# A change to a kernel

A Trainium2 kernel in raw Bass. Each change is traced through the code before it is run; then its result is given, and at the end why.

## The inputs

From the reference program:

~~~python
kernel_name = 'mk_flamingo_gated_d4_seqx_r8_09cd13'
~~~

The reference program's inputs, by name, type and shape:

~~~text
x: float32 [8, 256, 128]
ctx_1024: float32 [8, 64, 128]
mask_Bx1xSxS2_ff0: float32 [8, 1, 256, 64]
g_xattn: float32 [4]
g_ffn: float32 [4]
L0_xattn_Wq: float32 [128, 128]
L0_xattn_bq: float32 [128]
L0_xattn_Wkv: float32 [128, 256]
L0_xattn_bkv: float32 [256]
L0_xattn_Wo: float32 [128, 128]
L0_xattn_bo: float32 [128]
L0_ffn_expert_sel: float32 [16, 128]
L0_ffn_keys: float32 [16, 128, 32]
L0_ffn_values: float32 [16, 32, 128]
L0_ffn_route_scale: float32 [1]
L1_xattn_Wq: float32 [128, 128]
L1_xattn_Wk: float32 [128, 128]
L1_xattn_Wv: float32 [128, 128]
L1_xattn_gate: float32 [1, 16, 1, 1]
L1_xattn_ln_g: float32 [128]
L1_xattn_ln_b: float32 [128]
L1_xattn_Wp: float32 [128, 128]
L1_xattn_bp: float32 [128]
L1_ffn_router_w: float32 [128, 8]
L1_ffn_w1: float32 [8, 128, 352]
L1_ffn_v1: float32 [8, 128, 352]
L1_ffn_w2: float32 [8, 352, 128]
L1_ffn_bias: float32 [128]
L2_xattn_Wq: float32 [128, 128]
L2_xattn_bq: float32 [128]
L2_xattn_Wk: float32 [128, 128]
L2_xattn_bk: float32 [128]
L2_xattn_Wv: float32 [128, 128]
L2_xattn_bv: float32 [128]
L2_xattn_Wo: float32 [128, 128]
L2_xattn_bo: float32 [128]
L2_ffn_w_gate: int32 [384, 128]
L2_ffn_w_up: int32 [384, 128]
L2_ffn_w_down: int32 [128, 384]
L3_xattn_Wq: float32 [128, 512]
L3_xattn_Wk: float32 [128, 512]
L3_xattn_Wv: float32 [128, 512]
L3_xattn_Wo: float32 [512, 128]
L3_xattn_bo: float32 [128]
L3_ffn_gate_w: float32 [128, 8]
L3_ffn_gate_bias: float32 [8]
L3_ffn_w_gate: float32 [8, 128, 64]
L3_ffn_w_up: float32 [8, 128, 64]
L3_ffn_w_down: float32 [8, 64, 128]
L3_ffn_sw_gate: float32 [128, 128]
L3_ffn_sw_up: float32 [128, 128]
L3_ffn_sw_down: float32 [128, 128]
~~~

## The kernel

This version passes the check below. Parts that the changes do not touch are left out, as marked.

~~~python
from contextlib import ExitStack
import concourse.bass as bass
from concourse import mybir
F32 = mybir.dt.float32
F32R = mybir.dt.float32r
BF16 = mybir.dt.bfloat16
I32 = mybir.dt.int32
ALU = mybir.AluOpType
ACT = mybir.ActivationFunctionType
AX_X = mybir.AxisListType.X
P = 128
B, S, D, S2 = 8, 256, 128, 64
NT = B * S // P
LN_EPS = 1e-5
H, HD = 16, 8
NG, GH = 4, 4
# ... lines 17 to 23 left out
TOK = 512
NI = B * S // TOK
# ... lines 26 to 38 left out
def settled(eng, sem):
    eng.sem_inc(sem["settled"], 1)
class Program:
    def __init__(self, nc, ctx, ins, out):
        self.nc, self.ins, self.out = nc, ins, out
        self.ctx = ctx
        sb = self.sb
        self.x = sb("x", [P, NT, D], F32)
        self.const = sb("const", [P, NCONST], F32)
        self.ctx_t2 = sb("ctx_t2", [P, B, 2, S2], F32)
# ... lines 49 to 54 left out
        self.st6 = sb("st6", [P, NT, 6], F32)
        self.eps = sb("eps", [P, NT], F32)
# ... lines 57 to 62 stand in the diff
        self.nsem += 1
        return self.nc.alloc_semaphore(name=f"s{self.nsem}_{name}")
    def sems(self, *names):
        return {name: self.sem(name) for name in names}
# ... lines 67 to 69 left out
    def id(self, n=P):
# ... lines 71 to 73 left out
def setup(pr):
    nc, ins = pr.nc, pr.ins
    with nc.cleanup_on_exit(), ExitStack() as scope:
# ... lines 77 to 79 left out
        turn = pr.bank[0]
        with nc.Block() as block:
            @block.sync
            def _(sp):
                sp.dma_start(pr.const[:], ins["const"]).then_inc(const_in, 16)
                sp.dma_start(tmp[:], ins["ctx_1024"].rearrange("(a b) s d -> (b s) a d", b=2)).then_inc(ctx_in, 16)
                xv = ins["x"].rearrange("b (t p) d -> p (b t) d", p=P)
                for h in range(2):
                    sp.dma_start(pr.x[:, 8 * h:8 * h + 8], xv[:, 8 * h:8 * h + 8]).then_inc(x_in, 16)
# ... lines 89 to 94 stand in the diff
                        (w[:, 1, 0], ins["L1_xattn_Wq"]), (w[:, 1, 1], ins["L1_xattn_Wk"]),
                        (w[:, 1, 2], ins["L1_xattn_Wv"]), (w[:, 1, 3], ins["L1_xattn_Wp"]),
# ... lines 97 to 102 stand in the diff
            def _(pe):
                pe.wait_ge(const_in, 16)
# ... lines 105 to 163 left out
FIRST_2 = (
    ("p_bias",), ("p_const",), ("p_moments", 0), ("p_wx", 1), ("p_bias_c",), ("p_zero",), ("mask_in", 0), ("p_wx", 0), ("p_kc", 0), ("scale", 0),
    ("mask", 0), ("keys", 0, 0), ("p_bo",), ("turn", 0), ("p_kc", 1), ("keys", 0, 1), ("proj", 0, 0), ("p_moments", 1), ("p_kc", 2), ("p_kc", 3),
    ("scores", 0, 0, 0), ("proj", 0, 1), ("p_vc", 0), ("keys", 0, 2), ("keys", 0, 3), ("scores", 0, 1, 0), ("maxima", 0, 0), ("p_vc", 1),
    ("proj", 0, 2),
# ... lines 169 to 175 stand in the diff
    nc, ins = pr.nc, pr.ins
    gated = own_keys
    n = f"L{layer}"
    NS = 5 if own_keys else 1
    U = NG * NS
    MASK_SCALE = -1e9 / scale
    with nc.cleanup_on_exit(), ExitStack() as scope:
        def sb(name, shape, dt=F32):
            return scope.enter_context(nc.sbuf_tensor(f"{n}_{name}", shape, dt))
        wf = sb("wf", [P, 4, D]) if gated else None
        wx = sb("wx", [P, 4, NG * P], F32R)
        kc_all = sb("kc_all", [P, NG, B, S2], F32R)
        kc = sb("kc", [P, NG, GH, S2], F32R)
# ... lines 189 to 195 stand in the diff
        bo = sb("bo", [P, D])
# ... lines 197 to 199 left out
        rstd = sb("rstd", [P, NT])
        xn = sb("xn", [P, 2, D])
        xt_hi = sb("xt_hi", [P, S], F32R)
        xt_lo = sb("xt_lo", [P, S], F32R)
# ... lines 204 to 241 left out
        sem = pr.sems("bias_dma", "bias_in", "bo_in", "gate_in", "mask_dma", "settled", "wf_turned", "wf_ready", "bias_spread", "bias_turned", "bias_ready", "wx_set",
                     "wx_ready", "kc_sum", "kc_hi", "kc_split", "vc_sum", "vc_kept", "vg_weights", "vg_sum", "vg_kept", "gate_tanh", "mx_zero", "pool_set",
                     "bo_gated", "ones_set", "const_set", "stats", "moments", "var_eps",
                     "rstd", "xn_ready", "xn_turned", "xt_hi", "xt_lo", "proj_done", "proj_hi", "qk_split", "kc_ready",
                     "sc_done", "sc_taken", "m_ready", "m_turned", "m_hi", "hq_ready", "m_split", "st_done", "exp_done", "v_proj",
                     "v_ready", "v_spread", "vc_ready", "pv_done", "ot_taken", "o_turned", "rc_ready", "o_norm", "o_stats", "o_moments", "o_round",
# ... lines 248 to 252 left out
        b_proj, b_turn, b_sc, b_st, b_mt, b_o = (pr.bank[0], pr.bank[1], pr.bank[2:4], pr.bank[4:6], pr.bank[6], pr.bank[7])
# ... lines 254 to 262 left out
        def passes(eng, does):
            for step, *at in first:
                if step in does:
                    does[step](*at)
            for v in range(-2, B + 3):
                for step, db, *at in table:
                    if step in does and 0 <= v + db < B and (step, v + db, *at) not in first:
                        does[step](v + db, *at)
        with nc.Block() as block:
            @block.sync
# ... lines 273 to 282 stand in the diff
                        sp.dma_start(bias_row[0:1, :, :].rearrange("a r d -> a (r d)")[:, at:at + m],
                                     ins[name].rearrange("(a n) -> a n", a=1)).then_inc(sem["bias_in"], 16)
                        at += m
                if gated:
                    sp.dma_start(gate_row[:], ins["L1_xattn_gate"].rearrange("a h b c -> (a h b c)").partition_broadcast(P)).then_inc(sem["gate_in"], 16)
# ... lines 288 to 293 stand in the diff
                                 ins["L0_ffn_values"].rearrange("(c e) h v -> (e h) c v", e=4)).then_inc(sem["w0_in"], 16)
                if own_keys:
                    def expert(e):
                        dst = raw[:, 0]
                        es = bass.ds(e, 1)
                        sp.dma_start(dst[:, 0:352].unsqueeze(1), ins["L1_ffn_w1"][es].rearrange("e p f -> p e f")).then_inc(sem["stage_in"], 16)
                        sp.dma_start(dst[:, 352:704].unsqueeze(1), ins["L1_ffn_v1"][es].rearrange("e p f -> p e f")).then_inc(sem["stage_in"], 16)
                        sp.dma_start(dst[:, 704:960].rearrange("p (e k v) -> p e k v", e=1, k=2),
                                     ins["L1_ffn_w2"][es, 0:256].rearrange("e (k p) v -> p e k v", p=P)).then_inc(sem["stage_in"], 16)
                        sp.dma_start(dst[0:96, 960:1088].unsqueeze(1), ins["L1_ffn_w2"][es, 256:352].rearrange("e p v -> p e v")).then_inc(sem["stage_in"], 16)
# ... lines 304 to 308 left out
            def _(pool):
                def p_moments(k):
                    cols = (slice(0, 2), slice(2, NT))[k]
                    pool.wait_ge(sem["moments"], k + 1)
                    pool.tensor_tensor(ve[:, cols], mv[:, cols, 1], pr.eps[:, cols], ALU.add).then_inc(sem["var_eps"], 1)
                    pool.wait_ge(sem["var_eps"], k + 1)
                    pool.tensor_tensor(rstd[:, cols], ve[:, cols], pr.neg_half[:, cols], ALU.pow).then_inc(sem["rstd"], 1)
# ... lines 316 to 343 left out
                def keys(b, g):
# ... lines 345 to 349 left out
                def values(b):
# ... lines 351 to 353 left out
                    src = vc_all[:, bass.ds(b, 1)].rearrange("p e (a s d) -> p (e a) s d", s=2, d=HD)
# ... lines 355 to 358 left out
                def spread(b):
                    values(b)
                    if own_keys:
# ... lines 362 to 364 left out
                        dst = vs[:].rearrange("p k (a s) c -> p k a (s c)", s=2)
                        for kt in range(2):
                            for s in range(2):
                                src = v_own[:, kt].rearrange("p (a s d) -> p a s d", s=2, d=HD)[:, :, s]
# ... lines 369 to 410 left out
            def _(pe):
                def p_wf():
                    if gated:
                        for i in range(4):
                            last = pe.transpose(b_sc[0][:, i * P:(i + 1) * P], w_raw[i], pr.id())
# ... lines 416 to 422 stand in the diff
                        pe.wait_ge(sem["wx_ready"], 2)
                    need(pe, sem["kc_split"], g - 1)
                    cols = slice(g * P, (g + 1) * P)
                    bank = b_st[g % 2]
                    pe.matmul(bank[:], wx[:, 2, cols], pr.ctx_hi[:], start=True, stop=False)
                    pe.matmul(bank[:], wx[:, 2, cols], pr.ctx_lo[:], start=False, stop=False)
                    pe.matmul(bank[:], wx[:, 3, cols], pr.ctx_hi[:], start=False, stop=True).then_inc(sem["kc_sum"], 1)
# ... lines 430 to 434 left out
                            pe.wait_ge(sem["bias_in"], 16 * {0: 3, 2: 4}[layer])
# ... lines 436 to 456 left out
                    need(pe, sem["xt_lo"], b)
# ... lines 458 to 467 left out
                def proj(b, g):
                    pe.wait_ge(sem["xt_lo"], b + 1)
# ... lines 470 to 472 left out
                    cols = slice(g * P, (g + 1) * P)
# ... lines 474 to 479 left out
                def scores(b, g, i):
# ... lines 481 to 501 left out
                def maxima(b, g):
# ... lines 503 to 512 left out
                def weights(b, g, i):
# ... lines 514 to 540 left out
                def values(b):
                    if own_keys:
                        need(pe, sem["x_done"], b - 1)
                        pe.wait_ge(sem["xt_lo"], b + 1)
# ... lines 545 to 547 left out
                def pv(b, o, i):
# ... lines 549 to 574 left out
                        pe.wait_ge(sem["xt_lo"], B)
# ... lines 576 to 578 left out
                        pe.wait_ge(sem["xt_lo"], b + 3)
# ... lines 580 to 670 left out
            def _(dve):
# ... lines 672 to 675 left out
                    last.then_inc(sem["moments"], 1)
# ... lines 677 to 693 left out
                def p_wx(i):
# ... lines 695 to 699 left out
                    if gated:
                        src, hi, lo = src[:, :, 0:3], hi[:, :, 0:3], lo[:, :, 0:3]
# ... lines 702 to 729 left out
                    dve.wait_ge(sem["rstd"], 1 if b == 0 else 2)
# ... lines 731 to 737 left out
                    dve.tensor_tensor(xt_lo[:], b_turn[:, 0:S], xt_hi[:].bitcast(F32), ALU.subtract).then_inc(sem["xt_lo"], 1)
# ... lines 739 to 744 left out
                def proj(b, g):
# ... lines 746 to 751 left out
                def scores(b, g, i):
# ... lines 753 to 755 left out
                    bank = b_sc[(at + i) % 2][:]
# ... lines 757 to 769 left out
                    dst = mx[:, g % 2].rearrange("p t j c -> p (t j) c")[:, :, at_row:at_row + 2]
# ... lines 771 to 776 left out
                def maxima(b, g):
# ... lines 778 to 820 left out
def attention3(pr):
    nc, ins = pr.nc, pr.ins
    scale = HD3 ** -0.5
    NC = 4
# ... lines 825 to 837 stand in the diff
        vb = sb("vb", [P, NC, 2, HD3])
        sel3 = sb("sel3", [P, NC, P], F32R)
# ... lines 840 to 842 left out
        rstd = sb("rstd", [P, NT])
        xn = sb("xn", [P, 2, D])
        xt_hi = sb("xt_hi", [P, S], F32R)
        xt_lo = sb("xt_lo", [P, S], F32R)
# ... lines 847 to 851 left out
        pt = sb("pt", [P, NC, S])
        rs = sb("rs", [P, S])
        hr = sb("hr", [P, S])
        rb = sb("rb", [P, 2, 512])
# ... lines 856 to 862 stand in the diff
        b_q, b_turn, b_sc, b_sum, b_st, b_o = (pr.bank[0], pr.bank[1], (pr.bank[2], pr.bank[6]), pr.bank[3], pr.bank[4:6], (pr.bank[7], pr.bank[3]))
        b_mt = b_sc[0]
        tg = pr.gates[:, 3:4]
        def passes(eng, does):
            for v in range(-2, B + 3):
                for step, db, *at in STEPS_3:
                    if step in does and 0 <= v + db < B:
                        does[step](v + db, *at)
# ... lines 871 to 880 stand in the diff
                for a, name in ((1536, "L3_ffn_sw_gate"), (1664, "L3_ffn_sw_up"), (1792, "L3_ffn_sw_down")):
                    sp.dma_start(raw3[:, a:a + P], ins[name]).then_inc(sem["w3_in"], 16)
            @block.gpsimd
            def _(pool):
                pool.wait_ge(sem["moments"], 1)
                pool.tensor_tensor(ve[:], mv[:, :, 1], pr.eps[:], ALU.add).then_inc(sem["var_eps"], 1)
                pool.wait_ge(sem["var_eps"], 1)
                pool.tensor_tensor(rstd[:], ve[:], pr.neg_half[:], ALU.pow).then_inc(sem["rstd"], 1)
# ... lines 889 to 898 stand in the diff
                    pool.tensor_tensor(xb, xb, bo[:].unsqueeze(1).to_broadcast([P, 2, D]), ALU.add).then_inc(sem["x_bias"], 1)
                def keys(b, h):
                    need(pool, sem["st_done"], b * 2 + (h - 1))
                    pairs = slice(2 * h, 2 * h + 2)
# ... lines 903 to 906 left out
                def split(b):
                    if isinstance(b, int) and b == 0:
                        pool.wait_ge(sem["w3_in"], 96)
                        pool.tensor_copy(pr.big_hi[:, 1152:1152 + 1920], raw3[:]).then_inc(sem["w3_hi"], 1)
                        pool.wait_ge(sem["w3_hi"], 1)
# ... lines 912 to 917 stand in the diff
                                                  pr.c("half")[:, s:s + 1].unsqueeze(2).to_broadcast([P, NC, HD3]), ALU.mult)
                    last.then_inc(sem["vb_ready"], 1)
                    split(b)
# ... lines 921 to 935 stand in the diff
                    pe.wait_ge(sem["xn_ready"], b + 1)
                    need(pe, sem["xt_lo"], b)
# ... lines 938 to 941 left out
                def proj(b, h):
                    pe.wait_ge(sem["xt_lo"], b + 1)
                    need(pe, sem["q_taken"], b * 2 + h)
                    for e in range(2):
                        cols = slice((2 * h + e) * P, (2 * h + e + 1) * P)
                        o = b_q[:, e * S:(e + 1) * S]
                        pe.matmul(o, wq_hi[:, cols], xt_hi[:], start=True, stop=False)
# ... lines 949 to 954 stand in the diff
                    if t == 0:
# ... lines 956 to 962 left out
                def maxima(b):
# ... lines 964 to 967 left out
                def weights(b, h):
# ... lines 969 to 976 left out
                def sums(b):
# ... lines 978 to 982 left out
                def pv(b, h):
# ... lines 984 to 993 left out
                def divide(b, h):
# ... lines 995 to 998 left out
                def y(b):
                    pe.wait_ge(sem["o_taken"], b * 2 + 2)
# ... lines 1001 to 1028 stand in the diff
                    act.copy(q[:, 2 * h:2 * h + 2].rearrange("p c s -> p (c s)"), b_q[:]).then_inc(sem["q_taken"], 1)
                def maxima(b):
                    act.wait_ge(sem["m_turned"], b + 1)
                    need(act, sem["m_split"], b)
                    act.activation(hm[:].bitcast(F32R), b_mt[:, 0:S], ACT.Copy, scale=pr.c("a16")).then_inc(sem["m_hi"], 1)
                def weights(b, h):
                    need(act, sem["o_done"], b * 2 + (h - 1))
                    act.wait_ge(sem["st_done"], b * 2 + h + 1)
                    act.activation(pt[:, 2 * h:2 * h + 2].rearrange("p c s -> p (c s)"), b_st[h][:], ACT.Exp, scale=scale).then_inc(sem["exp_done"], 1)
                def parts(b):
                    act.wait_ge(sem["r_ready"], b + 1)
                    need(act, sem["r_split"], b)
                    act.activation(hr[:].bitcast(F32R), rs[:], ACT.Copy, scale=pr.c("a16")).then_inc(sem["r_hi"], 1)
                def divide(b, h):
# ... lines 1043 to 1061 stand in the diff
                    need(dve, sem["xn_turned"], b)
                    for t in range(2):
                        tile = bass.ds(b * 2 + t, 1)
                        last = dve.tensor_scalar(xn[:, t:t + 1], pr.x[:, tile], mv[:, tile, 0], rstd[:, tile], ALU.subtract, ALU.mult)
                    last.then_inc(sem["xn_ready"], 1)
                def turn(b):
                    dve.wait_ge(sem["xt_hi"], b + 1)
                    need(dve, sem["q_done"], b * 2)
                    dve.tensor_tensor(xt_lo[:], b_turn[:, 0:S], xt_hi[:].bitcast(F32), ALU.subtract).then_inc(sem["xt_lo"], 1)
                def scores(b, t):
# ... lines 1072 to 1080 left out
                def maxima(b):
# ... lines 1082 to 1084 left out
                def sums(b):
# ... lines 1086 to 1088 left out
                def parts(b):
# ... lines 1090 to 1092 left out
                def divide(b, h):
# ... lines 1094 to 1104 left out
def ffn(pr, layer):
    nc, ins = pr.nc, pr.ins
# ... lines 1107 to 1109 left out
    E = {0: E0, 1: E1, 2: 0, 3: E3}[layer]
# ... lines 1111 to 1114 left out
    T = TOK // P
# ... lines 1116 to 1142 left out
    with nc.cleanup_on_exit(), ExitStack() as scope:
        def sb(name, shape, dt=F32):
            return scope.enter_context(nc.sbuf_tensor(f"{n}_{name}", shape, dt))
        mv = sb("mv", [P, NT, 2])
        ve = sb("ve", [P, NT])
        rstd = sb("rstd", [P, NT])
        xn = sb("xn", [P, T, D])
        xt_hi = sb("xt_hi", [P, NI, TOK], F32R)
        xt_lo = sb("xt_lo", [P, NI, TOK], F32R)
# ... lines 1152 to 1176 left out
        if layer == 0:
            sel_rows = sb("sel_rows", [E0, D])
# ... lines 1179 to 1185 stand in the diff
            gtop = sb("gtop", [P, T, 8])
            gwant = sb("gwant", [P, T, 8])
            gleft = sb("gleft", [P, T, NG3 + 8 - 2])
        sem = pr.sems("mask_dma", "loaded", "prep_pe", "prep_act", "prep_dve", "settled", "stats", "moments", "var_eps", "rstd", "xn_ready", "xn_turned",
# ... lines 1190 to 1195 left out
        b_y, b_turn = pr.bank[5], pr.bank[7]
        tg = pr.gates[:, 4 + layer:5 + layer]
        hi, lo = pr.big_hi, pr.big_lo
# ... lines 1199 to 1202 left out
        PREP_DVE = {0: 5, 1: 4, 2: 6, 3: 6}[layer]
        PREP_ACT = {0: 0, 1: 0, 2: 3, 3: 0}[layer]
        LOADED = 16 * {0: 2, 1: 2, 2: 3, 3: 2}[layer]
# ... lines 1206 to 1236 left out
        def passes(eng, does):
            def run(steps):
                for step, *at in steps:
                    if step in does:
                        does[step](*at)
            first = front(0)
            run([("moments", 0)] + first[0] + [("moments", 1)] + first[1] + [("moments", 2)])
            for stage in first[2:]:
                run(stage)
            run([("moments", 3)])
            run(order(0))
            for i in range(1, NI):
                run(order(i))
            run(flush)
        with nc.Block() as block:
            @block.sync
            def _(sp):
                if layer == 0:
                    loads = ((sel_rows[:], ins["L0_ffn_expert_sel"]), (extra[:, 0:1], ins["L0_ffn_route_scale"].partition_broadcast(P)))
# ... lines 1256 to 1264 stand in the diff
                    sp.dma_start(dst, src).then_inc(sem["loaded"], 16)
                if layer == 1:
                    for h in range(2):
                        sp.dma_start(pr.mask2[:, :, h], ins["mask_Bx1xSxS2_ff0"].rearrange("b a (t p) s -> p (b a t) s", p=P)).then_inc(sem["mask_dma"], 16)
                    sp.wait_ge(sem["mask_dma"], 32)
            @block.gpsimd
            def _(pool):
                def moments(i):
                    cols = slice(i * T, i * T + T)
                    pool.wait_ge(sem["moments"], i + 1)
                    pool.tensor_tensor(ve[:, cols], mv[:, cols, 1], pr.eps[:, cols], ALU.add).then_inc(sem["var_eps"], 1)
                    pool.wait_ge(sem["var_eps"], i + 1)
                    pool.tensor_tensor(rstd[:, cols], ve[:, cols], pr.neg_half[:, cols], ALU.pow).then_inc(sem["rstd"], 1)
# ... lines 1278 to 1286 left out
                    pool.tensor_tensor(h[0:m, r], h[0:m, r], gb[0:m, gate_slot(c)], ALU.mult).then_inc(sem["h_done"], 1)
# ... lines 1288 to 1294 stand in the diff
                    for m in range(3):
                        pe.wait_ge(sem["prep_dve"], m + 1)
# ... lines 1297 to 1303 stand in the diff
                        need(pe, sem["gts_ready"], i)
                    else:
                        need(pe, sem["x_done"], i)
                        need(pe, sem["xt_lo"], i)
# ... lines 1308 to 1312 left out
                    pe.wait_ge(sem["xt_lo"], i + 1)
# ... lines 1314 to 1322 left out
                def up(i, c):
                    m = rows(c)
                    first, second, _down = weights_at(c)
# ... lines 1326 to 1331 stand in the diff
                        pe.matmul(bank[0:m], hi[:, at:at + m], xl, start=False, stop=False)
                        last = pe.matmul(bank[0:m], lo[:, at:at + m], xh, start=False, stop=True)
# ... lines 1334 to 1357 left out
                        pe.wait_ge(sem["xt_lo"], i + 2)
# ... lines 1359 to 1367 left out
            def _(act):
                if layer == 2:
                    for m in range(3):
                        act.wait_ge(sem["prep_pe"], m + 1)
                        act.copy(hi[:, m * 384:(m + 1) * 384], pr.bank[m][:, 0:384]).then_inc(sem["prep_act"], 1)
                if layer == 1:
                    act.wait_ge(sem["loaded"], LOADED)
# ... lines 1375 to 1380 left out
                def logits(i):
                    scores = b_turn[:, 0:T * E].rearrange("p (t e) -> p t e", e=E)
# ... lines 1383 to 1419 left out
            def _(dve):
                count = [0]
                def prep(ins_):
                    count[0] += 1
                    ins_.then_inc(sem["prep_dve"], 1)
                    dve.wait_ge(sem["prep_dve"], count[0])
                def moments(i):
                    for tile in range(i * T, i * T + T):
                        last = dve.bn_stats(pr.st6[:, tile], pr.x[:, tile])
                    last.then_inc(sem["stats"], 1)
                    dve.wait_ge(sem["stats"], i + 1)
                    settled(dve, sem)
                    for tile in range(i * T, i * T + T):
                        last = dve.bn_aggr(mv[:, tile], pr.st6[:, tile])
# ... lines 1434 to 1446 stand in the diff
                    prep(dve.memset(want[:], SENTINEL))
                    prep(dve.tensor_copy(sel[:], pr.c({0: "self0", 1: "e8", 3: "self3"}[layer])))
                    dve.wait_ge(sem["loaded"], LOADED)
                if layer == 0:
                    dve.wait_ge(sem["prep_pe"], 1)
                    prep(dve.tensor_copy(router[:], b_turn[:, 0:E0]))
# ... lines 1453 to 1460 stand in the diff
                    dve.wait_ge(sem["rstd"], i + 1)
                    for t in range(T):
# ... lines 1463 to 1468 stand in the diff
                    dve.tensor_tensor(xt_lo[:, at].rearrange("p a t -> p (a t)"), b_turn[:],
                                      xt_hi[:, at].rearrange("p a t -> p (a t)").bitcast(F32), ALU.subtract).then_inc(sem["xt_lo"], 1)
                def logits(i):
# ... lines 1472 to 1489 left out
                    if layer == 1:
                        scores = b_turn[:, 0:T * E].rearrange("p (t e) -> p t e", e=E)
# ... lines 1492 to 1561 left out
def ffn_wide(pr, layer):
    nc, ins = pr.nc, pr.ins
    n_ = f"L{layer}f"
    C = {0: 4, 3: 5}[layer]
    E = {0: E0, 3: E3}[layer]
# ... lines 1567 to 1571 left out
    T = TOK // P
# ... lines 1573 to 1586 left out
    with nc.cleanup_on_exit(), ExitStack() as scope:
        def sb(name, shape, dt=F32):
            return scope.enter_context(nc.sbuf_tensor(f"{n_}_{name}", shape, dt))
        mv = sb("mv", [P, NT, 2])
        ve = sb("ve", [P, NT])
        rstd = sb("rstd", [P, NT])
        xn = sb("xn", [P, 2, T, D])
        xt_hi = sb("xt_hi", [P, NI, TOK], F32R)
        xt_lo = sb("xt_lo", [P, NI, TOK], F32R)
# ... lines 1596 to 1625 left out
        sem = pr.sems("loaded", "prep_pe", "prep_dve", "settled", "stats", "moments", "var_eps", "rstd", "xn_ready", "gx_zero", "xn_turned",
                      "xt_raw", "xt_hi", "xt_lo", "logits_done", "logits_exp", "routed", "gates_turned", "gates_hi",
                      "gts_ready", "up_done", "gate_done", "act_done", "half_done", "h_done", "gate_copied", "hi_done", "lo_dve", "lo_pool",
                      "down_done", "yt_ready", "y_turned", "x_done")
# ... lines 1630 to 1637 left out
        b_turn = pr.bank[7]
        tg = pr.gates[:, 4 + layer:5 + layer]
        hi, lo = pr.big_hi, pr.big_lo
        NROUTE = {0: 20, 3: 30}[layer]
        PREP_DVE = {0: 4, 3: 5}[layer]
# ... lines 1643 to 1666 left out
        def passes(eng, does):
            def run(steps):
                for step, at in steps:
                    if step in does:
                        does[step](at)
            run(first)
            for n in range(N):
                run(order(n))
            run(flush)
        with nc.Block() as block:
# ... lines 1677 to 1683 left out
                    sp.dma_start(dst, src).then_inc(sem["loaded"], 16)
# ... lines 1685 to 1688 left out
                    pool.wait_ge(sem["moments"], i + 1)
                    pool.tensor_tensor(ve[:, cols], mv[:, cols, 1], pr.eps[:, cols], ALU.add).then_inc(sem["var_eps"], 1)
                    pool.wait_ge(sem["var_eps"], i + 1)
                    pool.tensor_tensor(rstd[:, cols], ve[:, cols], pr.neg_half[:, cols], ALU.pow).then_inc(sem["rstd"], 1)
# ... lines 1693 to 1712 left out
                pe.wait_ge(sem["loaded"], 32)
                if layer == 0:
                    pe.transpose(b_y[:, 0:E0], sel_rows[:], pr.id(E0)).then_inc(sem["prep_pe"], 1)
# ... lines 1716 to 1718 left out
                        pe.wait_ge(sem["xt_lo"], 1)
# ... lines 1720 to 1724 left out
                        pe.wait_ge(sem["prep_dve"], PREP_DVE)
# ... lines 1726 to 1734 left out
                        pe.wait_ge(sem["xt_lo"], NI)
# ... lines 1736 to 1744 left out
                    pe.wait_ge(sem["xt_lo"], i + 1)
# ... lines 1746 to 1817 left out
            def _(dve):
                count = [0]
                def prep(ins_):
                    count[0] += 1
                    ins_.then_inc(sem["prep_dve"], 1)
                    dve.wait_ge(sem["prep_dve"], count[0])
# ... lines 1824 to 1826 left out
                    last.then_inc(sem["stats"], 1)
                    dve.wait_ge(sem["stats"], i + 1)
# ... lines 1829 to 1831 left out
                    last.then_inc(sem["moments"], 1)
# ... lines 1833 to 1836 left out
                    dve.wait_ge(sem["loaded"], 32)
                    if layer == 0:
                        dve.wait_ge(sem["prep_pe"], 1)
# ... lines 1840 to 1844 left out
                def scale(i):
                    dve.wait_ge(sem["rstd"], i + 1)
# ... lines 1847 to 1853 left out
                    dve.tensor_tensor(xt_lo[:, i], b_front[i][:], xt_hi[:, i].bitcast(F32), ALU.subtract).then_inc(sem["xt_lo"], 1)
# ... lines 1855 to 1945 left out
def store(pr):
    stored = pr.sem("stored")
    with pr.nc.Block() as block:
        @block.sync
        def _(sp):
            ov = pr.out.rearrange("b (t p) d -> p (b t) d", p=P)
            for h in range(2):
                sp.dma_start(ov[:, 8 * h:8 * h + 8], pr.x[:, 8 * h:8 * h + 8]).then_inc(stored, 16)
            sp.wait_ge(stored, 32)
def build(nc, ins, out):
    with ExitStack() as ctx:
        pr = Program(nc, ctx, ins, out)
        setup(pr)
        attention(pr, 0, own_keys=False, masked=False, biased=True, scale=HD ** -0.5)
        ffn_wide(pr, 0)
# ... lines 1961 to 1969 stand in the diff
    import numpy as np
# ... lines 1971 to 1976 left out
    cols = {
# ... lines 1978 to 1995 left out
_INS = ["x", "ctx_1024", "mask_Bx1xSxS2_ff0", "g_xattn", "g_ffn",
# ... lines 1997 to 2005 left out
def kernel(**inputs):
# ... lines 2007 to 2011 left out
    arrays, ins = {}, {}
    values = {name: _np.ascontiguousarray(inputs[name]) for name in _INS}
    values["const"] = constants()
    for name, a in values.items():
        arrays[f"in_{name}_dram"] = a
        ins[name] = nc.dram_tensor(f"in_{name}_dram", a.shape, _mybir.dt.from_np(a.dtype), kind="ExternalInput").ap()
# ... lines 2018 to 2021 left out
~~~

## The check

Each version is built for the chip and then run in the instruction-level simulator with its race detector on. The run must end, and the outputs must be finite and agree with the reference within bounds. A version can fail by a data race, a semaphore race, a deadlock, NaN or inf, wrong values, a read of memory that it has not written, or a refusal by the build. The simulator fills memory that was never written with NaN and refuses most reads of bytes that still belong to an earlier tile.

## Change 1, to the kernel above

~~~diff
--- before.py
+++ after.py
@@ -57,6 +57,9 @@
         self.neg_half = sb("neg_half", [P, NT], F32)
         self.bank = [ctx.enter_context(nc.psum_tensor(f"bank{i}", [P, 512], F32)) for i in range(8)]
         self.nsem = 0
+        self.bias_t = {layer: sb(f"bias_t{layer}", [2 * NG, P], F32) for layer in (0, 2)}
+        self.bias_in = {layer: self.sem(f"bias_in{layer}") for layer in (0, 2)}
+        self.wi_in, self.w3_in = self.sem("wi_in"), self.sem("w3_in")
     def sb(self, name, shape, dt):
         return self.ctx.enter_context(self.nc.sbuf_tensor(name, shape, dt))
     def sem(self, name):
@@ -89,6 +92,13 @@
                 sp.dma_start(pr.gates[:, 0:4], ins["g_xattn"].partition_broadcast(P)).then_inc(g_in, 16)
                 sp.dma_start(pr.gates[:, 4:8], ins["g_ffn"].partition_broadcast(P)).then_inc(g_in, 16)
                 w = pr.w_att
+                def load_bias(layer):
+                    names = {0: ("L0_xattn_bq", "L0_xattn_bkv"), 2: ("L2_xattn_bq", "L2_xattn_bk")}[layer]
+                    for i, name in enumerate(names):
+                        for t in range(4):
+                            sp.dma_start(pr.bias_t[layer][NG * i:NG * i + NG].rearrange("g (h t d) -> g h t d", h=GH, t=4)[:, :, t],
+                                         ins[name][0:D].rearrange("(g h d) -> g h d", g=NG, h=GH)).then_inc(pr.bias_in[layer], 16)
+                load_bias(0)
                 for dst, src in (
                         (w[:, 0, 0], ins["L0_xattn_Wq"]), (w[:, 0, 1:3], ins["L0_xattn_Wkv"].rearrange("p (a n) -> p a n", a=2)),
                         (w[:, 0, 3], ins["L0_xattn_Wo"]),
@@ -97,6 +107,7 @@
                         (w[:, 2, 0], ins["L2_xattn_Wq"]), (w[:, 2, 1], ins["L2_xattn_Wk"]),
                         (w[:, 2, 2], ins["L2_xattn_Wv"]), (w[:, 2, 3], ins["L2_xattn_Wo"])):
                     sp.dma_start(dst, src).then_inc(w_in, 16)
+                load_bias(2)
                 sp.wait_ge(x_in, 32)
                 sp.wait_ge(w_in, 11 * 16)
             @block.tensor
@@ -169,7 +180,7 @@
 )
 STEPS_3 = (
     ("divide", -1, 0), ("pv", -1, 1), ("turn", 1), ("scale", 2), ("divide", -1, 1), ("weights", 0, 0), ("proj", 1, 0), ("weights", 0, 1),
-    ("values", 1), ("proj", 1, 1), ("pv", 0, 0), ("sums", 0), ("scores", 1, 0), ("scores", 1, 1), ("parts", 0), ("y", -1), ("keys", 2, 0),
+    ("context_values", 1), ("values", 1), ("proj", 1, 1), ("pv", 0, 0), ("sums", 0), ("scores", 1, 0), ("scores", 1, 1), ("parts", 0), ("y", -1), ("keys", 2, 0),
     ("keys", 2, 1), ("maxima", 1),
 )
 def attention(pr, layer, own_keys, masked, biased, scale, extra=None):
@@ -189,7 +200,7 @@
         vc_all = sb("vc_all", [P, B, D])
         vc = sb("vc", [P, H // 2, 32])
         bias_row = sb("bias_row", [1, 4, D]) if biased else None
-        bias_t = sb("bias_t", [2 * NG, P]) if biased else None
+        bias_t = pr.bias_t[layer] if biased else None
         bias_c = sb("bias_c", [P, 2, NG])
         bias_ca = sb("bias_ca", [P, 2, NG])
         ones1 = sb("ones1", [1, P])
@@ -273,10 +284,6 @@
             def _(sp):
                 if biased:
                     names = {0: ("L0_xattn_bq", "L0_xattn_bkv", "L0_xattn_bo"), 2: ("L2_xattn_bq", "L2_xattn_bk", "L2_xattn_bv", "L2_xattn_bo")}[layer]
-                    for i, (name, row) in enumerate({0: (("L0_xattn_bq", 0), ("L0_xattn_bkv", 0)), 2: (("L2_xattn_bq", 0), ("L2_xattn_bk", 0))}[layer]):
-                        for t in range(4):
-                            sp.dma_start(bias_t[NG * i:NG * i + NG].rearrange("g (h t d) -> g h t d", h=GH, t=4)[:, :, t],
-                                         ins[name][0:D].rearrange("(g h d) -> g h d", g=NG, h=GH)).then_inc(sem["bias_dma"], 16)
                     at = 0
                     for name in names:
                         m = ins[name].shape[0]
@@ -288,6 +295,15 @@
                     sp.dma_start(ln_gb[:, 0:1], ins["L1_xattn_ln_g"].rearrange("(p a) -> p a", a=1)).then_inc(sem["gate_in"], 16)
                     sp.dma_start(ln_gb[:, 1:2], ins["L1_xattn_ln_b"].rearrange("(p a) -> p a", a=1)).then_inc(sem["gate_in"], 16)
                 sp.dma_start(bo[:], ins[{0: "L0_xattn_bo", 1: "L1_xattn_bp", 2: "L2_xattn_bo"}[layer]].partition_broadcast(P)).then_inc(sem["bo_in"], 16)
+                if layer == 2:
+                    for dst, src in ((pr.wi[:, 0:3], ins["L2_ffn_w_gate"].rearrange("(c p) d -> p c d", p=P)),
+                                     (pr.wi[:, 3:6], ins["L2_ffn_w_up"].rearrange("(c p) d -> p c d", p=P)),
+                                     (pr.wi[:, 6:9], ins["L2_ffn_w_down"].rearrange("d (c p) -> d c p", p=P))):
+                        sp.dma_start(dst, src).then_inc(pr.wi_in, 16)
+                    for dst, src in ((pr.w3[:, 1], ins["L3_xattn_Wk"]), (pr.w3[:, 0], ins["L3_xattn_Wq"]), (pr.w3[:, 2], ins["L3_xattn_Wv"]),
+                                     (pr.w3[:, 3].rearrange("p (c n) -> p c n", n=D), ins["L3_xattn_Wo"].rearrange("(c p) n -> p c n", p=P)),
+                                     (pr.bo3[:], ins["L3_xattn_bo"].partition_broadcast(P))):
+                        sp.dma_start(dst, src).then_inc(pr.w3_in, 16)
                 if layer == 0:
                     sp.dma_start(raw0[:, 0].rearrange("p (e h) -> p e h", e=E0), ins["L0_ffn_keys"].rearrange("e p h -> p e h")).then_inc(sem["w0_in"], 16)
                     sp.dma_start(raw0[:, 1].rearrange("p (c v) -> p c v", c=4),
@@ -416,7 +432,7 @@
                         last.then_inc(sem["wf_turned"], 1)
                 def p_bias():
                     if biased:
-                        pe.wait_ge(sem["bias_dma"], 16 * 8)
+                        pe.wait_ge(pr.bias_in[layer], 16 * 8)
                         pe.transpose(b_sc[1][:, 0:2 * NG], bias_t[:], pr.id(2 * NG)).then_inc(sem["bias_turned"], 1)
                 def p_kc(g):
                     if g == 0:
@@ -825,13 +841,11 @@
     with nc.cleanup_on_exit(), ExitStack() as scope:
         def sb(name, shape, dt=F32):
             return scope.enter_context(nc.sbuf_tensor(f"L3_{name}", shape, dt))
-        wq = sb("wq", [P, 512])
-        wk = sb("wk", [P, 512])
-        wv = sb("wv", [P, 512])
-        wo = sb("wo", [P, NC, D])
+        wq, wk, wv = (pr.w3[:, i] for i in range(3))
+        wo = pr.w3[:, 3].rearrange("p (c n) -> p c n", n=D)
         wq_hi = sb("wq_hi", [P, 512], F32R)
         wq_lo = sb("wq_lo", [P, 512], F32R)
-        bo = sb("bo", [P, D])
+        bo = pr.bo3
         kt_all = sb("kt_all", [P, NC, B, S2])
         v_all = sb("v_all", [P, B, 512])
         kb = sb("kb", [P, NC, 2, S2])
@@ -856,7 +870,7 @@
         rt = sb("rt", [P, S], F32R)
         self_ = sb("self", [P, NC, P], F32R)
         on = sb("on", [P, NC, S])
-        sem = pr.sems("loaded", "w3_in", "prep_pe", "prep_act", "prep_dve", "settled", "prep_pool", "stats", "moments", "var_eps", "rstd",
+        sem = pr.sems("w3_in", "v_done", "v_taken", "prep_pe", "prep_act", "prep_dve", "settled", "prep_pool", "stats", "moments", "var_eps", "rstd",
                      "xn_ready", "xn_turned", "xt_hi", "xt_lo", "q_done", "q_taken", "kb_ready", "sc_done", "sc_taken", "m_ready",
                      "m_turned", "m_hi", "hq_ready", "m_split", "st_done", "exp_done", "sum_done", "r_ready", "r_hi", "r_split", "r_cast", "r_copied", "o_done", "o_taken", "y_done",
                      "x_bias", "x_done", "w3_hi", "vb_ready")
@@ -871,10 +885,6 @@
         with nc.Block() as block:
             @block.sync
             def _(sp):
-                for dst, src in ((wq[:], ins["L3_xattn_Wq"]), (wk[:], ins["L3_xattn_Wk"]), (wv[:], ins["L3_xattn_Wv"]),
-                                 (wo[:], ins["L3_xattn_Wo"].rearrange("(c p) n -> p c n", p=P)),
-                                 (bo[:], ins["L3_xattn_bo"].partition_broadcast(P))):
-                    sp.dma_start(dst, src).then_inc(sem["loaded"], 16)
                 for a, name in ((0, "L3_ffn_w_gate"), (512, "L3_ffn_w_up")):
                     sp.dma_start(raw3[:, a:a + 512].rearrange("p (e i) -> p e i", e=E3), ins[name].rearrange("e p i -> p e i")).then_inc(sem["w3_in"], 16)
                 sp.dma_start(raw3[:, 1024:1536].rearrange("p (c v) -> p c v", c=4), ins["L3_ffn_w_down"].rearrange("(c e) i v -> (e i) c v", e=2)).then_inc(sem["w3_in"], 16)
@@ -889,10 +899,10 @@
                 pool.memset(kb[:], 0.0).then_inc(sem["prep_pool"], 1)
                 pool.memset(vb[:], 0.0).then_inc(sem["prep_pool"], 1)
                 pool.memset(mx[:], 0.0).then_inc(sem["prep_pool"], 1)
-                pool.wait_ge(sem["loaded"], 80)
+                pool.wait_ge(pr.w3_in, 80)
                 pool.tensor_scalar(bo[:], bo[:], tg, None, ALU.mult).then_inc(sem["prep_pool"], 1)
                 pool.wait_ge(sem["prep_pool"], 4)
-                pool.wait_ge(sem["prep_act"], 12)
+                pool.wait_ge(sem["prep_act"], 4)
                 def turn(b):
                     pool.wait_ge(sem["xn_ready"], b + 1)
                     xb = pr.x[:, tiles(b, 2)]
@@ -912,6 +922,7 @@
                         pool.tensor_tensor(pr.big_lo[:, 1152:1152 + 1920], raw3[:], pr.big_hi[:, 1152:1152 + 1920].bitcast(F32), ALU.subtract)
                 def values(b):
                     need(pool, sem["o_done"], b * 2)
+                    pool.wait_ge(sem["v_taken"], b + 1)
                     src = v_all[:, bass.ds(b, 1)].rearrange("p e (c s d) -> p (e c) s d", c=NC, s=2)
                     for s in range(2):
                         last = pool.tensor_tensor(vb[:, :, s], src[:, :, s],
@@ -921,15 +932,10 @@
                 passes(pool, {"turn": turn, "keys": keys, "values": values})
             @block.tensor
             def _(pe):
-                pe.wait_ge(sem["loaded"], 80)
+                pe.wait_ge(pr.w3_in, 80)
                 for c in range(NC):
                     pe.matmul(pr.bank[c][:], wk[:, c * P:(c + 1) * P], pr.ctx_t2[:, :, 0], start=True, stop=True).then_inc(sem["prep_pe"], 1)
-                for e in range(B):
-                    bank = pr.bank[(NC + e) % 8]
-                    if e >= 4:
-                        pe.wait_ge(sem["prep_act"], e - 4 + 1)
-                    pe.matmul(bank[:], pr.ctx_t2[:, e].rearrange("p a s -> p (a s)"), wv[:], start=True, stop=True).then_inc(sem["prep_pe"], 1)
-                pe.wait_ge(sem["prep_act"], 12)
+                pe.wait_ge(sem["prep_act"], 4)
                 pe.wait_ge(sem["prep_dve"], 4)
                 pe.wait_ge(sem["prep_pool"], 4)
                 def turn(b):
@@ -949,6 +955,9 @@
                         pe.matmul(o, wq_hi[:, cols], xt_lo[:], start=False, stop=False)
                         last = pe.matmul(o, wq_lo[:, cols], xt_hi[:], start=False, stop=True)
                     last.then_inc(sem["q_done"], 1)
+                def context_values(b):
+                    pe.wait_ge(sem["xt_lo"], b + 1)
+                    pe.matmul(b_turn[:], pr.ctx_t2[:, b].rearrange("p a s -> p (a s)"), wv[:], start=True, stop=True).then_inc(sem["v_done"], 1)
                 def scores(b, t):
                     pe.wait_ge(sem["q_taken"], b * 2 + 2)
                     pe.wait_ge(sem["kb_ready"], b * 2 + 2)
@@ -1001,28 +1010,28 @@
                     if isinstance(b, int) and b == B - 1:
                         pe.wait_ge(sem["x_done"], B - 1)
                     elif isinstance(b, int) and b == B - 2:
-                        pe.wait_ge(sem["xt_lo"], B)
+                        pe.wait_ge(sem["v_taken"], B)
                         pe.wait_ge(sem["x_done"], B - 2)
                     else:
-                        pe.wait_ge(sem["xt_lo"], b + 3)
+                        pe.wait_ge(sem["v_taken"], b + 3)
                     for t in range(2):
                         for c in range(NC):
                             last = pe.matmul(b_turn[:, t * P:(t + 1) * P], on[:, c, t * P:(t + 1) * P], wo[:, c], start=(c == 0), stop=(c == NC - 1))
                     last.then_inc(sem["y_done"], 1)
-                passes(pe, {"turn": turn, "proj": proj, "scores": scores, "maxima": maxima, "weights": weights,
+                passes(pe, {"turn": turn, "context_values": context_values, "proj": proj, "scores": scores, "maxima": maxima, "weights": weights,
                             "sums": sums, "pv": pv, "divide": divide, "y": y})
             @block.scalar
             def _(act):
                 for c in range(NC):
                     act.wait_ge(sem["prep_pe"], c + 1)
                     act.copy(kt_all[:, c].rearrange("p b s -> p (b s)"), pr.bank[c][:]).then_inc(sem["prep_act"], 1)
-                for e in range(B):
-                    act.wait_ge(sem["prep_pe"], NC + e + 1)
-                    act.copy(v_all[:, e], pr.bank[(NC + e) % 8][:]).then_inc(sem["prep_act"], 1)
                 def turn(b):
                     act.wait_ge(sem["xn_turned"], b + 1)
                     need(act, sem["q_done"], b * 2)
                     act.copy(xt_hi[:], b_turn[:, 0:S]).then_inc(sem["xt_hi"], 1)
+                def context_values(b):
+                    act.wait_ge(sem["v_done"], b + 1)
+                    act.copy(v_all[:, b], b_turn[:]).then_inc(sem["v_taken"], 1)
                 def proj(b, h):
                     need(act, sem["st_done"], b * 2 + (h - 1))
                     act.wait_ge(sem["q_done"], b * 2 + h + 1)
@@ -1043,19 +1052,18 @@
                     act.wait_ge(sem["r_cast"], b * 2 + h + 1)
                     need(act, sem["o_taken"], b * 2 + (h - 1))
                     act.copy(rb[:, h], b_st[h][:]).then_inc(sem["r_copied"], 1)
-                passes(act, {"turn": turn, "proj": proj, "maxima": maxima, "weights": weights, "parts": parts, "divide": divide})
+                passes(act, {"turn": turn, "context_values": context_values, "proj": proj, "maxima": maxima, "weights": weights, "parts": parts, "divide": divide})
             @block.vector
             def _(dve):
                 for tile in range(NT):
                     last = dve.bn_aggr(mv[:, tile], pr.st6[:, tile])
                 last.then_inc(sem["moments"], 1)
-                dve.wait_ge(sem["loaded"], 80)
+                dve.wait_ge(pr.w3_in, 80)
                 dve.tensor_copy(wq_hi[:], wq[:]).then_inc(sem["prep_dve"], 1)
                 dve.wait_ge(sem["prep_dve"], 1)
                 dve.tensor_tensor(wq_lo[:], wq[:], wq_hi[:].bitcast(F32), ALU.subtract).then_inc(sem["prep_dve"], 1)
                 dve.tensor_scalar(sel3[:].rearrange("p c n -> p (c n)"), pr.c("self3"), -1.0, None, ALU.mult).then_inc(sem["prep_dve"], 1)
                 dve.tensor_copy(self_[:].rearrange("p c n -> p (c n)"), pr.c("self3")).then_inc(sem["prep_dve"], 1)
-                dve.wait_ge(sem["prep_act"], 12)
                 dve.wait_ge(sem["prep_pool"], 3)
                 dve.wait_ge(sem["rstd"], 1)
                 def scale_x(b):
@@ -1179,7 +1187,7 @@
         if layer == 1:
             bias_col = sb("bias_col", [P, 1])
         if layer == 2:
-            wi = sb("wi", [P, 9, P], I32)
+            wi = pr.wi
             wf = sb("wf", [P, 9, P])
         if layer == 3:
             gs = sb("gs", [P, T, NG3 + 8 - 2])
@@ -1256,9 +1264,7 @@
                 elif layer == 1:
                     loads = ((router[:], ins["L1_ffn_router_w"]), (bias_col[:], ins["L1_ffn_bias"].rearrange("(p a) -> p a", a=1)))
                 elif layer == 2:
-                    loads = ((wi[:, 0:3], ins["L2_ffn_w_gate"].rearrange("(c p) d -> p c d", p=P)),
-                             (wi[:, 3:6], ins["L2_ffn_w_up"].rearrange("(c p) d -> p c d", p=P)),
-                             (wi[:, 6:9], ins["L2_ffn_w_down"].rearrange("d (c p) -> d c p", p=P)))
+                    loads = ()
                 else:
                     loads = ((router[:], ins["L3_ffn_gate_w"]), (extra[:], ins["L3_ffn_gate_bias"].partition_broadcast(P)))
                 for dst, src in loads:
@@ -1288,7 +1294,8 @@
                 passes(pool, {"moments": moments, "mul": mul} if POOL_GATES else {"moments": moments})
             @block.tensor
             def _(pe):
-                pe.wait_ge(sem["loaded"], LOADED)
+                if layer != 2:
+                    pe.wait_ge(sem["loaded"], LOADED)
                 if layer == 0:
                     pe.transpose(b_turn[:, 0:E0], sel_rows[:], pr.id(E0)).then_inc(sem["prep_pe"], 1)
                 if layer == 2:
@@ -1297,7 +1304,8 @@
                         for k in range(3):
                             last = pe.transpose(pr.bank[m][:, k * P:(k + 1) * P], wf[:, 3 * m + k], pr.id())
                         last.then_inc(sem["prep_pe"], 1)
-                pe.wait_ge(sem["prep_dve"], PREP_DVE)
+                if layer != 2:
+                    pe.wait_ge(sem["prep_dve"], PREP_DVE)
                 def turn(i):
                     pe.wait_ge(sem["xn_ready"], i + 1)
                     if E:
@@ -1326,6 +1334,8 @@
                     xh = xt_hi[:, bass.ds(i, 1)].rearrange("p a t -> p (a t)")
                     xl = xt_lo[:, bass.ds(i, 1)].rearrange("p a t -> p (a t)")
                     pe.wait_ge(sem["xt_lo"], i + 1)
+                    if layer == 2 and i == 0 and c == 0:
+                        pe.wait_ge(sem["prep_dve"], PREP_DVE)
                     need(pe, sem["half_done"], i * C + (c - distance(c) + 1))
                     for at, bank in ((first, b_g[c % NS]),) + (((second, b_u[c % NS]),) if HAS_UP else ()):
                         pe.matmul(bank[0:m], hi[:, at:at + m], xh, start=True, stop=False)
@@ -1434,13 +1444,9 @@
                     last.then_inc(sem["moments"], 1)
                 moments(0)
                 if layer == 2:
-                    dve.wait_ge(sem["loaded"], LOADED)
+                    dve.wait_ge(pr.wi_in, 48)
                     for m in range(3):
                         prep(dve.tensor_scalar(wf[:, 3 * m:3 * m + 3], wi[:, 3 * m:3 * m + 3], 1.0 / 127.0, None, ALU.mult))
-                    for m in range(3):
-                        cols = slice(m * 384, (m + 1) * 384)
-                        dve.wait_ge(sem["prep_act"], m + 1)
-                        prep(dve.tensor_tensor(lo[:, cols], pr.bank[m][:, 0:384], hi[:, cols].bitcast(F32), ALU.subtract))
                 if E:
                     prep(dve.memset(gx[:], 0.0))
                     prep(dve.memset(cand[:], SENTINEL))
@@ -1453,8 +1459,6 @@
                 if layer == 3:
                     prep(dve.memset(gs[:], SENTINEL))
                     prep(dve.memset(gwant[:], SENTINEL))
-                PREPARED = count[0]
-                assert PREPARED == PREP_DVE, PREPARED
                 dve.sem_inc(sem["x_done"], 1)
                 def scale(i):
                     need(dve, sem["xn_turned"], i)
@@ -1463,6 +1467,13 @@
                         tile = bass.ds(i * T + t, 1)
                         last = dve.tensor_scalar(xn[:, t:t + 1], pr.x[:, tile], mv[:, tile, 0], rstd[:, tile], ALU.subtract, ALU.mult)
                     last.then_inc(sem["xn_ready"], 1)
+                    if layer == 2 and i == 0:
+                        low_weights()
+                def low_weights():
+                    for m in range(3):
+                        cols = slice(m * 384, (m + 1) * 384)
+                        dve.wait_ge(sem["prep_act"], m + 1)
+                        prep(dve.tensor_tensor(lo[:, cols], pr.bank[m][:, 0:384], hi[:, cols].bitcast(F32), ALU.subtract))
                 def turn(i):
                     dve.wait_ge(sem["xt_hi"], i + 1)
                     at = bass.ds(i, 1)
@@ -1961,9 +1972,10 @@
         attention(pr, 1, own_keys=True, masked=False, biased=False, scale=HD ** -0.5)
         with nc.sbuf_tensor("mask2", [P, NT, 2, S2], F32) as pr.mask2:
             ffn(pr, 1)
+        with nc.sbuf_tensor("wi", [P, 9, P], I32) as pr.wi, nc.sbuf_tensor("w3", [P, 4, 512], F32) as pr.w3, nc.sbuf_tensor("bo3", [P, D], F32) as pr.bo3:
             attention(pr, 2, own_keys=False, masked=True, biased=True, scale=D ** -0.5)
-        ffn(pr, 2)
-        attention3(pr)
+            ffn(pr, 2)
+            attention3(pr)
         ffn_wide(pr, 3)
         store(pr)
 def constants():
~~~

### Trace

1. The hunks in order.
 - Program: adds `bias_t` for layers 0 and 2, `bias_in` per layer, `wi_in` and `w3_in`.
 - setup: `load_bias(0)` and `load_bias(2)`, eight DMAs each, on the sync queue.
 - STEPS_3: adds `("context_values", 1)` before `("values", 1)`.
 - attention: `bias_t` aliases the Program tensor, its DMAs leave this block, and PE waits on `pr.bias_in[layer]`. In layer 2 the sync queue now loads `pr.wi`, `pr.w3` and `pr.bo3`.
 - attention3: weights come from `pr.w3` and `pr.bo3`. The eight value matmuls move from the prologue to a per-batch step through `b_turn` (bank 1), with `v_done` and `v_taken`.
 - ffn: layer 2 takes `wi = pr.wi`, drops its loads, and runs `low_weights` inside `scale(0)`; PE's wait on `PREP_DVE` moves to `up(0, 0)`.
 - build: a new `with` for `wi`, `w3` and `bo3` around attention 2, ffn 2 and attention3.

2. Bias. Two names times four values of `t` give 8 DMAs and 128 counts; `pe.wait_ge(pr.bias_in[layer], 16 * 8)` waits for all of them. Setup does not wait for these, but the semaphores and tensors are allocated in Program, outside any `cleanup_on_exit` scope. The full count means landed data, as the Trainium skill's page "DMA: Bandwidth & Descriptors" states. The step closes on that wait.

3. New names. `self.nsem = 0` stands before the first `self.sem`, and `sem` prefixes a running number, so `pr.w3_in` and `sem["w3_in"]` are two semaphores. Counts: three DMAs into `wi_in` give 48, and DVE waits 48. Five into `w3_in` give 80; PE, Pool and DVE each wait 80. `wq, wk, wv` are `pr.w3[:, 0..2]`; the loads put Wk in slot 1, Wq in slot 0, Wv in slot 2 and Wo in slot 3, which agrees.

4. attention3, bank 1. Could `context_values(b)` overwrite `b_turn` while DVE still subtracts from it? It waits `xt_lo >= b + 1`, which that subtraction raises. Can the next `turn` overwrite the bank before ACT has copied the values?
 - At v = -1, PE runs turn(0), context_values(0), proj(0,0), proj(0,1), scores(0,0). The last waits `q_taken >= 2`. ACT runs its context_values(0) copy before its proj copies, and ACT's queue is FIFO, so the v_all copy precedes `q_taken` 2. turn(1) at v = 0 follows on PE.
 - Middle trip v = 3: y(2) waits `v_taken >= 5`; context_values(4) of the same trip gives 5, issued earlier in the table.
 - End: y(6) waits `v_taken >= 8` and the last copy gives 8. y(7) follows y(6) on PE, so the copy is behind it.

5. Pool's `values(b)` waits `v_taken >= b + 1` before reading `v_all[b]`, and each b has its own slot. `prep_act` now totals 4, and the waits on Pool and PE ask 4. DVE loses its wait for 12, but its printed prologue touches only `wq`, `wq_hi`, `wq_lo` and the selectors, none of which ACT writes. PE still waits for the four key copies before any step uses banks 0 to 3.

6. ffn 2. DVE raises `prep_dve` to 3 for `wf`. PE transposes into banks 0, 1 and 2 behind counts 1, 2 and 3, and ACT copies each to `hi`. `scale(0)` then raises `xn_ready` and runs three subtractions behind `prep_act` 1, 2 and 3, bringing `prep_dve` to 6. PE's turn(0) writes bank 7, not 0 to 2, and its `up(0, 0)` waits for 6 before writing with `hi` or `lo`. Is there a cycle? DVE's wait needs only PE's prologue and ACT's copies, none of which needs `xn_ready`. With E = 0 the E-only preps are skipped, so 3 + 3 = 6. No deadlock here.

7. build. Before, the lines were `with nc.sbuf_tensor("mask2", ...) as pr.mask2:` with `ffn(pr, 1)` and `attention(pr, 2, ...)` both indented below it. The added line stands at the outer indentation, between the two. `attention(pr, 2, ...)` keeps its indentation and so now belongs to the new `with`. Hence `mask2` is released when `ffn(pr, 1)` returns, and attention 2 runs after its release.

8. Does attention 2 need those bytes? ffn 1 loads them: `sp.dma_start(pr.mask2[:, :, h], ...)` for two halves, then waits 32, and nothing printed in ffn 1 computes with them. Attention 2 is the call with `masked=True`, its table has `("mask_in", 0)` and `("mask", 0)`, and its printed sync code loads no mask of its own. The exact reading line is left out, but the only purpose of the buffer held across both calls is this read, through the attribute `pr.mask2`, which Python keeps after the `with` ends.

9. Who owns the bytes next? `mask2` took 16 * 2 * 64 * 4 = 8192 bytes per partition. The next allocation is `wi`, 9 * 128 * 4 = 4608 bytes, then `w3`, 4 * 512 * 4 = 8192. If the freed space is reused from its start, `wi` covers the first 4608 bytes of the mask and `w3` the remaining 3584.

10. Order. In attention 2 the sync queue issues bias rows, `bo`, then at once
 `sp.dma_start(dst, src).then_inc(pr.wi_in, 16)` and the `w3` loads. No printed wait for a mask reader stands before them. The mask steps go batch by batch over eight batches, while these DMAs run from near the block's start. The completion counts are awaited only in ffn 2 and attention3, so nothing orders the mask reads against those writes in either direction. Could the block entry order them? No: both sides lie inside attention 2's block. The result would be two unordered accesses to the same SBUF bytes, and weights read as mask in some batches.

11. Space: attention 2 exchanges 8192 bytes of mask for 13312 bytes of the new tensors, a small growth; the total cannot be formed from the printed lines.

12. Weighing. The semaphores, counts and banks of the other moves hold. The fault is the lost lifetime of `mask2`: the `wi` and `w3` DMAs are expected to write over it while attention 2 still reads it. The race detector should meet this before the output comparison. A refusal of the stale read, or wrong values from weights used as mask, are the lesser alternatives.

Verdict before the run: it fails with a data race (chance of passing: 6 in 100).

### Result

The version read memory that it had not written, or went out of bounds.

~~~text
RuntimeError: Attempt to read data for sbuf tensor mask2 (id: 124) accessed memory that's potentially conflicting with
  - wi (line 1975, 
~~~

## Trying a fix

Steps 7 to 9 found this: `mask2` (id 124) is released after `ffn(pr, 1)`, and the message names `wi` from line 1975, the added `with`, on its bytes. The message is cut after that entry. `mask2` must outlive `attention(pr, 2, ...)`; nesting it inside the new scope supplies that.

~~~diff
--- before.py
+++ after.py
@@ -1971,8 +1971,8 @@
         ffn_wide(pr, 0)
         attention(pr, 1, own_keys=True, masked=False, biased=False, scale=HD ** -0.5)
-        with nc.sbuf_tensor("mask2", [P, NT, 2, S2], F32) as pr.mask2:
-            ffn(pr, 1)
         with nc.sbuf_tensor("wi", [P, 9, P], I32) as pr.wi, nc.sbuf_tensor("w3", [P, 4, 512], F32) as pr.w3, nc.sbuf_tensor("bo3", [P, D], F32) as pr.bo3:
-            attention(pr, 2, own_keys=False, masked=True, biased=True, scale=D ** -0.5)
+            with nc.sbuf_tensor("mask2", [P, NT, 2, S2], F32) as pr.mask2:
+                ffn(pr, 1)
+                attention(pr, 2, own_keys=False, masked=True, biased=True, scale=D ** -0.5)
             ffn(pr, 2)
             attention3(pr)
~~~

All four tensors are live through attention 2, so no load lands on the mask, and `mask2` is released before `ffn(pr, 2)`. The new cost is space: ffn 1 now also holds 13312 bytes per partition, and attention 2 holds 21504 with the mask; neither total can be formed. The moved value matmuls, banks and counts were never reached by the failed run, so a hidden fault is possible, though the recounted waits agree. Chance of passing: 82 in 100.

The patched version passed the check.

The run confirms that `mask2`, held through attention 2, removes the refused read, and that the space suffices; the patched version was not run on a chip. The patch cures the fault and keeps every part of the change. It gives up 13312 bytes per partition during `ffn(pr, 1)`, which does not use them. That the failed run "never reached" the moved matmuls is a guess, since the reading line is left out.

## Why change 1 failed

The rule comes from the check and the message: most reads of bytes that now belong to another tensor are refused, whatever attribute still points at them. Before the change, one `with` held both `ffn(pr, 1)` and `attention(pr, 2, ...)`, so the mask's load and its use, likely in the mask steps, fell within one lifetime.

A chip could be harmed too: attention 2's own sync queue issues `sp.dma_start(dst, src).then_inc(pr.wi_in, 16)`, and no printed line orders those writes with the mask reads. A DMA landing first would put weight integers where mask values are expected. Not run on a chip.

The trace in hindsight. Steps 7 and 8 found the cause. The error is in step 12: "The race detector should meet this before the output comparison." It ranked "a refusal of the stale read" as a lesser alternative, without applying the check's own sentence, that the simulator "refuses most reads of bytes that still belong to an earlier tile". The message refuses the read because its bytes conflict with another tensor's, and does not report a race. The refused read should have ranked first.

Step 9's extent of `w3` over "the remaining 3584" bytes was conditional; the visible message confirms only `wi` before it breaks off.

Step 4 gives a false order for v = -1. In `STEPS_3`, `("proj", 1, 0)` stands before `("context_values", 1)`, so PE and ACT both run proj(0,0) before context_values(0), and the ACT copy to `v_all` precedes only the second proj copy. That second copy raises `q_taken` to 2, so the conclusion of step 4 stands.

Step 5 says the prologue of DVE touches only `wq`, `wq_hi`, `wq_lo` and the selectors; it also reads `pr.st6` and writes `mv`, which ACT does not write either, so the conclusion stands.

To carry over. When a new `with` for SBUF tensors is put between an existing `with` and its body, check which calls leave the old scope and still use its tensor. Where another tensor may have written those bytes before the read, rank a read through the freed handle as a refused read ahead of a race on them in this simulator.
